# A change to a kernel

A Trainium2 kernel in raw Bass. Each change is traced through the code before it is run; then its result is given, and at the end why.

## The kernel

This version passes the check below. Lines that stand in the diff are not repeated here, as marked.

~~~python
from contextlib import ExitStack
import concourse.bass as bass
from concourse import mybir
P = 128
F32 = mybir.dt.float32
F32R = mybir.dt.float32r
BF16 = mybir.dt.bfloat16
ACT = mybir.ActivationFunctionType
ALU = mybir.AluOpType
AX_X = mybir.AxisListType.X
# ... lines 11 to 28 stand in the diff
    w1: bass.AP,
    bn1_g: bass.AP,
    bn1_b: bass.AP,
    bn1_m: bass.AP,
    bn1_v: bass.AP,
    router_w: bass.AP,
    router_b: bass.AP,
    ew: bass.AP,
    ebn_g: bass.AP,
    ebn_b: bass.AP,
    ebn_m: bass.AP,
    ebn_v: bass.AP,
    w3: bass.AP,
    bn3_g: bass.AP,
    bn3_b: bass.AP,
    bn3_m: bass.AP,
    bn3_v: bass.AP,
    out: bass.AP,
):
    B, C1, H, W = x.shape
    C = w1.shape[0]
    C2 = w3.shape[0]
    E = router_w.shape[0]
    HW = H * W
    TAPS = ew.shape[3] * ew.shape[4]
    CENTER = TAPS // 2
    KC = C1 // P
    CO = C2 // P
    GATES = BLOCKS * E
    PARTS = 3
    NBN = 1 + E + CO
    n_chunks = B * HW // CHUNK
    n_pieces = B * HW // PIECE
    pieces_per_image = HW // PIECE
    sp_pieces = RING * pieces_per_image
    assert C == P and C1 == KC * P and C2 == CO * P and KC == 2 and CO == 2 and E == 4
    assert HW % PIECE == 0 and B * HW % CHUNK == 0 and n_chunks % PERIOD == 0 and n_chunks >= 2 * PERIOD
    assert n_pieces % sp_pieces == 0 and PIECE * RING == CHUNK * PERIOD
    x_v = x.rearrange("b (k p) h w -> b p k (h w)", p=P)
    out_v = out.rearrange("b (k p) h w -> b p k (h w)", p=P)
    ew_v = ew.rearrange("e o c h w -> o e (c h w)")
    w3_v = w3.rearrange("(j p) c -> p j c", p=P)
    ctx = ExitStack()
    with ctx:
        def sb(name, shape, dt=F32):
            return ctx.enter_context(nc.sbuf_tensor(name, shape, dt))
        def sem(name):
            return ctx.enter_context(nc.semaphore(name))
        x_ring = sb("x_ring", [P, KC, RING * PIECE])
        out_ring = sb("out_ring", [P, CO, RING * PIECE])
        x_hi = sb("x_hi", [P, 2, KC, CHUNK], F32R)
        x_lo = sb("x_lo", [P, 2, KC, CHUNK], F32R)
        tok_hi = sb("tok_hi", [P, TOK_SLOTS, CHUNK], F32R)
        tok_lo = sb("tok_lo", [P, TOK_SLOTS, CHUNK], F32R)
        y = sb("y", [P, E, CHUNK])
        acc = sb("acc", [P, E - 1, CHUNK])
        mix_hi = sb("mix_hi", [P, 2, CHUNK], F32R)
        mix_lo = sb("mix_lo", [P, 2, CHUNK], F32R)
        w1_raw = sb("w1_raw", [P, C1])
        w3_raw = sb("w3_raw", [P, CO, C])
        ew_raw = sb("ew_raw", [P, E, C * TAPS])
        rw_raw = sb("rw_raw", [E, C])
        w_scaled = sb("w_scaled", [P, KC + E + CO, P])
        wT_hi = sb("wT_hi", [P, KC + E + CO, P], F32R)
        wT_lo = sb("wT_lo", [P, KC + E + CO, P], F32R)
        router_rhs = sb("router_rhs", [P, 2, E], F32R)
        bn_g = sb("bn_g", [P, NBN])
        bn_b = sb("bn_b", [P, NBN])
        bn_m = sb("bn_m", [P, NBN])
        bn_v = sb("bn_v", [P, NBN])
        bn_root = sb("bn_root", [P, NBN])
        bn_r = sb("bn_r", [P, NBN])
        bn_t = sb("bn_t", [P, NBN])
        bn_scale = sb("bn_scale", [P, NBN])
# ... lines 103 to 109 stand in the diff
        beats = sb("beats", [P, 2 * BLOCKS, E, E])
        rank = sb("rank", G8)
        top = sb("top", [P, 2 * BLOCKS])
        second_logit = sb("second_logit", G8)
        second = sb("second", [P, 2 * BLOCKS])
        gap = sb("gap", [P, 2 * BLOCKS])
        tanh_gap = sb("tanh_gap", [P, 2 * BLOCKS])
        half_sel = sb("half_sel", G8)
        sign = sb("sign", G8)
        signed_tanh = sb("signed_tanh", G8)
# ... lines 120 to 127 stand in the diff
        ps_y = ctx.enter_context(nc.psum_tensor("ps_y", [P, 2, CHUNK], F32))
        ps_gate = ctx.enter_context(nc.psum_tensor("ps_gate", [P, 2, CHUNK], F32))
# ... lines 130 to 136 stand in the diff
        root_made = sem("root_made")
        w_folded = sem("w_folded")
        w_turned = sem("w_turned")
        w_high = sem("w_high")
        w_ready = sem("w_ready")
        x_loaded = [sem(f"x_loaded{n}") for n in range(RING)]
        out_free = [sem(f"out_free{n}") for n in range(RING)]
        x_hi_made = sem("x_hi_made")
        x_lo_made = sem("x_lo_made")
        conv_done = sem("conv_done")
        tok_silu = sem("tok_silu")
        tok_hi_made = sem("tok_hi_made")
        tok_lo_made = sem("tok_lo_made")
        router_done = sem("router_done")
        logits_read = sem("logits_read")
        gate_step = sem("gate_step")
        tanh_made = sem("tanh_made")
        part_made = sem("part_made")
        gate_turned = sem("gate_turned")
        gate_copied = sem("gate_copied")
        expert_done = sem("expert_done")
        y_made = sem("y_made")
        gate_spread = sem("gate_spread")
# ... lines 160 to 171 stand in the diff
            at = o % PERIOD * CHUNK
            return sorted({at // PIECE, (at + CHUNK - 1) // PIECE})
        def place(o):
# ... lines 175 to 194 stand in the diff
                for dst, bn1, ebn, bn3 in ((bn_v, bn1_v, ebn_v, bn3_v), (bn_g, bn1_g, ebn_g, bn3_g),
                                           (bn_b, bn1_b, ebn_b, bn3_b), (bn_m, bn1_m, ebn_m, bn3_m)):
                    sp.dma_start(dst[:, 0:1], bn1.rearrange("(p a) -> p a", a=1)).then_inc(params_in, 16)
                    sp.dma_start(dst[:, 1:1 + E], ebn.rearrange("e p -> p e")).then_inc(params_in, 16)
                    sp.dma_start(dst[:, 1 + E:NBN], bn3.rearrange("(j p) -> p j", p=P)).then_inc(params_in, 16)
            sp.dma_start(rb[:, :], router_b.rearrange("(a e) -> a e", a=1).to_broadcast([P, E])).then_inc(params_in, 16)
            sp.dma_start(w1_raw[:, :], w1).then_inc(params_in, 16)
            sp.dma_start(w3_raw[:, :, :], w3_v).then_inc(params_in, 16)
            sp.dma_start(rw_raw[:, :], router_w).then_inc(params_in, 16)
            sp.dma_start(ew_raw[:, :, :], ew_v).then_inc(params_in, 16)
            for n in range(RING):
                sp.sem_inc(out_free[n], 16)
            def load(image, k):
                ring = k % RING * PIECE
                off = k % pieces_per_image * PIECE
                sp.dma_start(x_ring[:, :, ring:ring + PIECE], x_v[image, :, :, off:off + PIECE])\
                    .then_inc(x_loaded[k % RING], 16)
            def store(image, k):
                ring = k % RING * PIECE
                off = k % pieces_per_image * PIECE
                sp.dma_start(out_v[image, :, :, off:off + PIECE], out_ring[:, :, ring:ring + PIECE])\
                    .then_inc(out_free[k % RING], 16)
            def piece(i, k, more):
                last_chunk = -(-(k + 1) * PIECE // CHUNK) - 1
                sp.wait_ge(res_added, i * (sp_pieces * PIECE // CHUNK) + (last_chunk + 1))
                store(i * RING + k // pieces_per_image, k)
                if more:
                    load(i * RING + (k + RING) // pieces_per_image, k + RING)
            for k in range(RING):
                load(0, k)
            sp_loops = n_pieces // sp_pieces
            if sp_loops > 1:
                with sp.Fori(0, sp_loops - 1) as i:
                    for k in range(sp_pieces):
                        piece(i, k, True)
            for k in range(sp_pieces):
                piece(sp_loops - 1, k, k + RING < sp_pieces)
            for n in range(RING):
                sp.wait_ge(out_free[n], 16 * (n_pieces // RING + 1))
        @block.gpsimd
        def _(pool):
            nc.gpsimd.memset(ident[:, :], 0.0).then_inc(consts_made, 1)
            nc.gpsimd.memset(ident_bf[:, :], 0.0).then_inc(consts_made, 1)
            nc.gpsimd.memset(select[:, :, :], 1.0).then_inc(consts_made, 1)
            nc.gpsimd.memset(tie[:, :, :], -TINY).then_inc(consts_made, 1)
            pool.wait_ge(consts_made, 4)
            for m in (ident, ident_bf):
                nc.gpsimd.affine_select(out=m[:, :], in_=m[:, :], compare_op=ALU.not_equal, fill=1.0, base=0,
                                        pattern=[[-1, P]], channel_multiplier=1).then_inc(consts_made, 1)
# ... lines 244 to 336 stand in the diff
            bn_done = 0
            def link(instruction):
                nonlocal bn_done
                bn_done += 1
                instruction.then_inc(bn_step, 1)
                dve.wait_ge(bn_step, bn_done)
            dve.wait_ge(params_in, 16 * 17)
            link(nc.vector.tensor_scalar(bn_t[:, :], bn_v[:, :], BN_EPS, None, ALU.add))
            dve.wait_ge(root_made, 1)
            link(nc.vector.reciprocal(bn_r[:, :], bn_root[:, :]))
            link(nc.vector.tensor_tensor(bn_t[:, :], bn_t[:, :], bn_r[:, :], ALU.mult))
            link(nc.vector.tensor_tensor(bn_t[:, :], bn_t[:, :], bn_r[:, :], ALU.mult))
            link(nc.vector.tensor_scalar(bn_t[:, :], bn_t[:, :], -0.5, 1.5, ALU.mult, ALU.add))
            link(nc.vector.tensor_tensor(bn_r[:, :], bn_r[:, :], bn_t[:, :], ALU.mult))
            link(nc.vector.tensor_tensor(bn_scale[:, :], bn_g[:, :], bn_r[:, :], ALU.mult))
            link(nc.vector.tensor_tensor(bn_t[:, :], bn_m[:, :], bn_scale[:, :], ALU.mult))
            link(nc.vector.tensor_tensor(shift[:, :], bn_b[:, :], bn_t[:, :], ALU.subtract))
            raws = [(w1_raw[:, k * P:(k + 1) * P], 0) for k in range(KC)]
            raws += [(ew_raw[:, e].rearrange("p (c t) -> p c t", t=TAPS)[:, :, CENTER], 1 + e) for e in range(E)]
            raws += [(w3_raw[:, j], 1 + E + j) for j in range(CO)]
            for m, (raw, b) in enumerate(raws):
                nc.vector.tensor_scalar(w_scaled[:, m], raw, bn_scale[:, b:b + 1], None, ALU.mult).then_inc(w_folded, 1)
            for m in range(len(raws) + 1):
                turned = ps_y[:, m % 2, 0:P] if m < len(raws) else ps_y[:, m % 2, 0:E]
                hi = wT_hi[:, m] if m < len(raws) else router_rhs[:, 0]
                lo = wT_lo[:, m] if m < len(raws) else router_rhs[:, 1]
                dve.wait_ge(w_turned, m + 1)
                nc.vector.tensor_copy(hi, turned).then_inc(w_high, 1)
# ... lines 365 to 456 stand in the diff
            pe.wait_ge(consts_made, 9)
            for m in range(KC + E + CO):
                pe.wait_ge(w_folded, m + 1)
                if m >= 2:
                    pe.wait_ge(w_ready, m - 1)
                nc.tensor.transpose(ps_y[:, m % 2, 0:P], w_scaled[:, m], ident[:, :]).then_inc(w_turned, 1)
            m = KC + E + CO
            pe.wait_ge(w_ready, m - 1)
            nc.tensor.transpose(ps_y[:, m % 2, 0:E], rw_raw[:, :], ident[0:E, 0:E]).then_inc(w_turned, 1)
            pe.wait_ge(w_ready, m + 1)
            def product(where, m0, hi, lo):
                terms = []
                for k in range(len(hi)):
                    terms += [(wT_hi[:, m0 + k], hi[k]), (wT_lo[:, m0 + k], hi[k]), (wT_hi[:, m0 + k], lo[k])]
# ... lines 471 to 544 stand in the diff
        "L0_conv_ebn_m", "L0_conv_ebn_v", "L0_conv_w3", "L0_conv_bn3_g", "L0_conv_bn3_b",
        "L0_conv_bn3_m", "L0_conv_bn3_v"]
def kernel(**inputs):
    import numpy as _np
    import concourse.bacc as _bacc
    from concourse import mybir as _mybir
    from concourse.bass_utils import run_bass_kernel_spmd as _run
    nc = _bacc.Bacc("TRN2", target_bir_lowering=False, num_devices=1)
    arrays, args = {}, []
    for name in _INS:
        a = _np.ascontiguousarray(inputs[name])
        arrays[f"in_{name}_dram"] = a
        args.append(nc.dram_tensor(f"in_{name}_dram", a.shape, _mybir.dt.from_np(a.dtype), kind="ExternalInput").ap())
    shape = inputs["x"].shape
    args.append(nc.dram_tensor("out_0_dram", shape, _mybir.dt.float32, kind="ExternalOutput").ap())
    moe_conv_kernel(nc, *args)
    r = _run(nc, [arrays], core_ids=[0])
    return r.results[0]["out_0_dram"]
~~~

## The check

Each version is built for the chip and then run in the instruction-level simulator with its race detector on. The run must end, and the outputs must be finite and agree with the reference within bounds. A version can fail by a data race, a semaphore race, a deadlock, NaN or inf, wrong values, a read of memory that it has not written, or a refusal by the build. The simulator fills memory that was never written with NaN and refuses most reads of bytes that still belong to an earlier tile.

## Change 1, to the kernel above

~~~diff
--- before.py
+++ after.py
@@ -11,18 +11,23 @@
 BN_EPS = 0.001
 CHUNK = 512
 BLOCKS = CHUNK // P
-PIECE = 1280
+PIECE = 640
 PERIOD = 10
 RING = PERIOD * CHUNK // PIECE
-LEAD = 4
 TOK_SLOTS = 5
+HEAD = 4
+LEAD = 6
+LAG = 3
 TINY = 1.1754943508222875e-38
 MIX_STEPS = 7
 MIX_MUL = [1, 2, 4, 6]
 MIX_ADD = [None, 3, 5, 7]
-GATE_OPS = ["logits", "diff", "beats", "rank", "top", "is_second", "second", "gap", "half_sel", "sign",
-            "signed_tanh", "weight", "rest", "low"]
+MIX_NEEDS = [None, 2, 4, 6]
+GATE_TURNS = [["logits", "diff", "beats", "rank", "top", "second_logit", "second"],
+              ["gap", "half_sel", "sign", "signed_tanh", "weight", "rest", "low"]]
+GATE_OPS = GATE_TURNS[0] + GATE_TURNS[1]
 GATE_AT = {name: n + 1 for n, name in enumerate(GATE_OPS)}
+PAIRS = PERIOD // 2
 def moe_conv_kernel(
     nc: bass.Bass,
     x: bass.AP,
@@ -103,7 +108,7 @@
         shift = sb("shift", [P, NBN])
         rb = sb("rb", [P, E])
         tie = sb("tie", [P, E, E])
-        raw_logits = sb("raw_logits", [P, 2, BLOCKS, E])
+        raw_logits = sb("raw_logits", [P, PAIRS, 2, BLOCKS, E])
         G8 = [P, 2 * BLOCKS, E]
         logits = sb("logits", G8)
         diff = sb("diff", [P, 2 * BLOCKS, E, E])
@@ -120,8 +125,8 @@
         weight = sb("weight", G8)
         rest = sb("rest", G8)
         gate_parts = sb("gate_parts", [P, 2 * BLOCKS, E, PARTS], BF16)
-        gates_T = sb("gates_T", [GATES * PARTS, 2, P], BF16)
-        select = sb("select", [GATES * PARTS, GATES, P], BF16)
+        gates_T = sb("gates_T", [2 * GATES * PARTS, PAIRS, P], BF16)
+        select = sb("select", [2 * GATES * PARTS, 2 * GATES, P], BF16)
         ident = sb("ident", [P, P])
         ident_bf = sb("ident_bf", [P, P], BF16)
         ps_tok = ctx.enter_context(nc.psum_tensor("ps_tok", [P, CHUNK], F32))
@@ -130,7 +135,7 @@
         ps_out = ctx.enter_context(nc.psum_tensor("ps_out", [P, CO, CHUNK], F32))
         ps_misc = ctx.enter_context(nc.psum_tensor("ps_misc", [P, CHUNK], F32))
         ps_logits = ps_misc[:, 0:BLOCKS * 2 * E].rearrange("p (b h e) -> p b h e", b=BLOCKS, h=2)
-        ps_gT = ps_misc[0:GATES * PARTS, 256:256 + P // 2].bitcast(BF16)
+        ps_gT = ps_misc[0:2 * GATES * PARTS, 256:256 + P // 2].bitcast(BF16)
         params_in = sem("params_in")
         consts_made = sem("consts_made")
         bn_step = sem("bn_step")
@@ -160,12 +165,20 @@
         mix_step = sem("mix_step")
         mix_hi_made = sem("mix_hi_made")
         mix_lo_made = sem("mix_lo_made")
-        out_done = sem("out_done")
-        out_silu = sem("out_silu")
+        out_done = [sem(f"out_done{j}") for j in range(CO)]
+        out_silu = [sem(f"out_silu{j}") for j in range(CO)]
         res_added = sem("res_added")
         block = ctx.enter_context(nc.Block())
+        def shifted(i, o, n, by):
+            return i, o + by, None if n is None else n + by
+        def exists(n):
+            return n is None or 0 <= n < n_chunks
+        def has_before(n, least):
+            return n is None or n >= least
         def count(i, o, each=1, plus=0):
             return i * (each * PERIOD) + (each * o + plus)
+        def pairs(i, o, each=1, plus=0):
+            return i * (each * PAIRS) + (each * (o // 2) + plus)
         def rounds(i, o):
             return i + o // PERIOD
         def pieces_of(o):
@@ -175,20 +188,13 @@
             at = o % PERIOD * CHUNK
             return slice(at, at + CHUNK)
         def run_steps(engine, step):
-            for s in range(-LEAD - 1, LEAD + 1):
+            for s in range(-LEAD, HEAD):
                 step(0, s, s)
-            loops = n_chunks // PERIOD - 1
-            with engine.Fori(0, loops) as i:
+            with engine.Fori(0, n_chunks // PERIOD - 1) as i:
                 for u in range(PERIOD):
-                    step(i, LEAD + 1 + u, None)
-            for s in range(n_chunks - LEAD - 1, n_chunks + 2):
+                    step(i, HEAD + u, None)
+            for s in range(n_chunks - PERIOD + HEAD, n_chunks + LAG):
                 step(s // PERIOD, s % PERIOD, s)
-        def has(n, lead):
-            return n is None or 0 <= n + lead < n_chunks
-        def later(n, lead, least):
-            return n is None or n + lead >= least
-        def has_pair(n):
-            return n is None or (n // 2 >= -1 and 2 * (n // 2) + 2 < n_chunks)
         @block.sync
         def _(sp):
             with nc.allow_non_contiguous_dma(reason="batch norm parameters, once"):
@@ -244,93 +250,104 @@
             nc.gpsimd.affine_select(out=tie[:, :, :], in_=tie[:, :, :], compare_op=ALU.is_gt, fill=0.0, base=0,
                                     pattern=[[1, E], [-1, E]], channel_multiplier=0).then_inc(consts_made, 1)
             nc.gpsimd.affine_select(out=select[:, :, :], in_=select[:, :, :], compare_op=ALU.is_ge, fill=0.0,
-                                    base=0, pattern=[[-PARTS, GATES], [0, P]], channel_multiplier=1)\
+                                    base=0, pattern=[[-PARTS, 2 * GATES], [0, P]], channel_multiplier=1)\
                 .then_inc(consts_made, 1)
             pool.wait_ge(consts_made, 8)
             nc.gpsimd.affine_select(out=select[:, :, :], in_=select[:, :, :], compare_op=ALU.is_ge, fill=0.0,
-                                    base=PARTS - 1, pattern=[[PARTS, GATES], [0, P]], channel_multiplier=-1)\
+                                    base=PARTS - 1, pattern=[[PARTS, 2 * GATES], [0, P]], channel_multiplier=-1)\
                 .then_inc(consts_made, 1)
+            def split_x(i, o, n):
+                if exists(n):
+                    pool.wait_ge(x_hi_made, count(i, o, 1, 1))
+                    nc.gpsimd.tensor_tensor(x_lo[:, o % 2], x_ring[:, :, place(o)], x_hi[:, o % 2].bitcast(F32),
+                                            ALU.subtract).then_inc(x_lo_made, 1)
+            def residual(i, o, n):
+                if exists(n):
+                    for j in range(CO):
+                        pool.wait_ge(out_silu[j], count(i, o, 1, 1))
+                    nc.gpsimd.tensor_tensor(out_ring[:, :, place(o)], out_ring[:, :, place(o)],
+                                            x_ring[:, :, place(o)], ALU.add).then_inc(res_added, 1)
             def step(i, o, n):
-                if has(n, LEAD + 1):
-                    c = o + LEAD + 1
-                    pool.wait_ge(x_hi_made, count(i, c, 1, 1))
-                    nc.gpsimd.tensor_tensor(x_lo[:, c % 2], x_ring[:, :, place(c)], x_hi[:, c % 2].bitcast(F32),
-                                            ALU.subtract).then_inc(x_lo_made, 1)
-                if has(n, -2):
-                    c = o - 2
-                    pool.wait_ge(out_silu, count(i, c, CO, CO))
-                    nc.gpsimd.tensor_tensor(out_ring[:, :, place(c)], out_ring[:, :, place(c)],
-                                            x_ring[:, :, place(c)], ALU.add).then_inc(res_added, 1)
+                at = lambda by: shifted(i, o, n, by)
+                residual(*at(-3))
+                split_x(*at(5))
             run_steps(pool, step)
         @block.scalar
         def _(act):
             act.wait_ge(bn_step, 1)
             nc.scalar.activation(bn_root[:, :], bn_t[:, :], ACT.Sqrt).then_inc(root_made, 1)
-            def step(i, o, n):
-                if has(n, -1):
-                    c = o - 1
-                    act.wait_ge(mix_step, count(i, c, MIX_STEPS, MIX_STEPS))
-                    if later(n, -1, 2):
-                        act.wait_ge(out_done, count(i, c - 2, CO, CO))
-                    nc.scalar.activation(mix_hi[:, c % 2], ps_gate[:, 1], ACT.Copy).then_inc(mix_hi_made, 1)
-                if has(n, 0):
-                    act.wait_ge(gate_turned, count(i, o, 1, 1))
-                    if later(n, 0, 2):
-                        act.wait_ge(gate_spread, count(i, o - 2, E, E))
-                    nc.scalar.activation(gates_T[:, o % 2], ps_gT, ACT.Copy).then_inc(gate_copied, 1)
-                def expert(e):
+            def high_x(i, o, n):
+                if exists(n):
+                    for ring in pieces_of(o):
+                        act.wait_ge(x_loaded[ring], rounds(i, o) * 16 + 16)
+                    if has_before(n, 2):
+                        act.wait_ge(conv_done, count(i, o - 2, 1, 1))
+                    nc.scalar.activation(x_hi[:, o % 2], x_ring[:, :, place(o)], ACT.Copy).then_inc(x_hi_made, 1)
+            def token_silu(i, o, n):
+                if exists(n):
+                    act.wait_ge(conv_done, count(i, o, 1, 1))
+                    nc.scalar.activation(ps_tok[:, :], ps_tok[:, :], ACT.Silu, bias=shift[:, 0:1]).then_inc(tok_silu, 1)
+            def high_tokens(i, o, n):
+                if exists(n):
+                    act.wait_ge(tok_silu, count(i, o, 1, 1))
+                    if has_before(n, TOK_SLOTS):
+                        act.wait_ge(expert_done, count(i, o - TOK_SLOTS, E, E))
+                    nc.scalar.activation(tok_hi[:, o % TOK_SLOTS], ps_tok[:, :], ACT.Copy).then_inc(tok_hi_made, 1)
+            def gap_tanh(i, o, n):
+                if exists(n) and o % 2 == 1:
+                    act.wait_ge(gate_step, pairs(i, o, len(GATE_OPS), GATE_AT["gap"]))
+                    nc.scalar.activation(tanh_gap[:, :], gap[:, :], ACT.Tanh, scale=0.5).then_inc(tanh_made, 1)
+            def high_gates(i, o, n):
+                if exists(n) and o % 2 == 1:
+                    act.wait_ge(gate_step, pairs(i, o, len(GATE_OPS), GATE_AT["weight"]))
+                    if has_before(n, 2):
+                        act.wait_ge(gate_turned, pairs(i, o))
+                    nc.scalar.activation(gate_parts[:, :, :, 0], weight[:, :, :], ACT.Copy).then_inc(part_made, 1)
+            def middle_gates(i, o, n):
+                if exists(n) and o % 2 == 1:
+                    act.wait_ge(gate_step, pairs(i, o, len(GATE_OPS), GATE_AT["rest"]))
+                    nc.scalar.activation(gate_parts[:, :, :, 1], rest[:, :, :], ACT.Copy).then_inc(part_made, 1)
+            def copy_gates(i, o, n):
+                if exists(n) and o % 2 == 0:
+                    act.wait_ge(gate_turned, pairs(i, o, 1, 1))
+                    nc.scalar.activation(gates_T[:, o // 2 % PAIRS], ps_gT, ACT.Copy).then_inc(gate_copied, 1)
+            def expert_silu(i, o, n, e):
+                if exists(n):
                     act.wait_ge(expert_done, count(i, o, E, e + 1))
-                    if later(n, 0, 1):
+                    if has_before(n, 1):
                         act.wait_ge(mix_step, count(i, o - 1, MIX_STEPS, MIX_MUL[e]))
                     nc.scalar.activation(y[:, e], ps_y[:, e % 2], ACT.Silu, bias=shift[:, 1 + e:2 + e])\
                         .then_inc(y_made, 1)
-                def out_half(j):
-                    c = o - 2
-                    act.wait_ge(out_done, count(i, c, CO, j + 1))
-                    for ring in pieces_of(c):
-                        act.wait_ge(out_free[ring], rounds(i, c) * 16 + 16)
-                    nc.scalar.activation(out_ring[:, j, place(c)], ps_out[:, j], ACT.Silu,
-                                         bias=shift[:, 1 + E + j:2 + E + j]).then_inc(out_silu, 1)
-                if has(n, 0):
-                    expert(0)
-                if has(n, -2):
-                    out_half(0)
-                if has(n, 0):
-                    expert(1)
-                if has(n, LEAD):
-                    c = o + LEAD
-                    act.wait_ge(conv_done, count(i, c, 1, 1))
-                    nc.scalar.activation(ps_tok[:, :], ps_tok[:, :], ACT.Silu, bias=shift[:, 0:1]).then_inc(tok_silu, 1)
-                if has(n, -2):
-                    out_half(1)
-                if has(n, LEAD):
-                    act.wait_ge(tok_silu, count(i, c, 1, 1))
-                    if later(n, LEAD, TOK_SLOTS):
-                        act.wait_ge(expert_done, count(i, c - TOK_SLOTS, E, E))
-                    nc.scalar.activation(tok_hi[:, c % TOK_SLOTS], ps_tok[:, :], ACT.Copy).then_inc(tok_hi_made, 1)
-                if has(n, 0):
-                    expert(2)
-                pair = i * (PERIOD // 2) + (o // 2 + 1)
-                if has_pair(n) and o % 2 == 1:
-                    act.wait_ge(gate_step, pair * len(GATE_OPS) + GATE_AT["weight"])
-                    if has(n, 0):
-                        act.wait_ge(gate_turned, count(i, o, 1, 1))
-                    nc.scalar.activation(gate_parts[:, :, :, 0], weight[:, :, :], ACT.Copy).then_inc(part_made, 1)
-                if has(n, LEAD + 1):
-                    c = o + LEAD + 1
-                    for ring in pieces_of(c):
-                        act.wait_ge(x_loaded[ring], rounds(i, c) * 16 + 16)
-                    if later(n, LEAD + 1, 2):
-                        act.wait_ge(conv_done, count(i, c - 2, 1, 1))
-                    nc.scalar.activation(x_hi[:, c % 2], x_ring[:, :, place(c)], ACT.Copy).then_inc(x_hi_made, 1)
-                if has_pair(n) and o % 2 == 1:
-                    act.wait_ge(gate_step, pair * len(GATE_OPS) + GATE_AT["rest"])
-                    nc.scalar.activation(gate_parts[:, :, :, 1], rest[:, :, :], ACT.Copy).then_inc(part_made, 1)
-                if has(n, 0):
-                    expert(3)
-                if has_pair(n) and o % 2 == 0:
-                    act.wait_ge(gate_step, pair * len(GATE_OPS) + GATE_AT["gap"])
-                    nc.scalar.activation(tanh_gap[:, :], gap[:, :], ACT.Tanh, scale=0.5).then_inc(tanh_made, 1)
+            def high_mix(i, o, n):
+                if exists(n):
+                    act.wait_ge(mix_step, count(i, o, MIX_STEPS, MIX_STEPS))
+                    if has_before(n, 2):
+                        for j in range(CO):
+                            act.wait_ge(out_done[j], count(i, o - 2, 1, 1))
+                    nc.scalar.activation(mix_hi[:, o % 2], ps_gate[:, 1], ACT.Copy).then_inc(mix_hi_made, 1)
+            def output_silu(i, o, n, j):
+                if exists(n):
+                    act.wait_ge(out_done[j], count(i, o, 1, 1))
+                    for ring in pieces_of(o):
+                        act.wait_ge(out_free[ring], rounds(i, o) * 16 + 16)
+                    nc.scalar.activation(out_ring[:, j, place(o)], ps_out[:, j], ACT.Silu,
+                                         bias=shift[:, 1 + E + j:2 + E + j]).then_inc(out_silu[j], 1)
+            def step(i, o, n):
+                at = lambda by: shifted(i, o, n, by)
+                output_silu(*at(-2), 0)
+                middle_gates(*at(1))
+                token_silu(*at(4))
+                expert_silu(*at(0), 0)
+                high_mix(*at(-1))
+                copy_gates(*at(0))
+                high_tokens(*at(4))
+                expert_silu(*at(0), 1)
+                expert_silu(*at(0), 2)
+                gap_tanh(*at(2))
+                high_x(*at(5))
+                expert_silu(*at(0), 3)
+                output_silu(*at(-2), 1)
+                high_gates(*at(2))
             run_steps(act, step)
         @block.vector
         def _(dve):
@@ -365,92 +382,97 @@
                 dve.wait_ge(w_high, m + 1)
                 nc.vector.tensor_tensor(lo, turned, hi.bitcast(F32), ALU.subtract).then_inc(w_ready, 1)
             dve.wait_ge(consts_made, 9)
-            def step(i, o, n):
-                pair = i * (PERIOD // 2) + (o // 2 + 1)
-                def gate(name, make, after=(), also=None):
-                    if not has_pair(n) or (GATE_AT[name] <= GATE_AT["gap"]) != (o % 2 == 0):
-                        return
-                    if after:
-                        dve.wait_ge(gate_step, pair * len(GATE_OPS) + max(GATE_AT[a] for a in after))
-                    if also:
-                        dve.wait_ge(*also)
-                    make().then_inc(gate_step, 1)
-                def mul(e):
+            all_pairs = [P, 2 * BLOCKS, E, E]
+            gate_make = {
+                "logits": lambda o: nc.vector.tensor_tensor(
+                    logits[:, :, :], raw_logits[:, o // 2 % PAIRS].rearrange("p a b e -> p (a b) e"),
+                    rb[:, :].unsqueeze(1).broadcast_to(G8), ALU.add),
+                "diff": lambda o: nc.vector.tensor_tensor(
+                    diff[:, :, :, :], logits[:, :, :].unsqueeze(2).broadcast_to(all_pairs),
+                    logits[:, :, :].unsqueeze(3).broadcast_to(all_pairs), ALU.subtract),
+                "beats": lambda o: nc.vector.tensor_tensor(
+                    beats[:, :, :, :], diff[:, :, :, :], tie[:, :, :].unsqueeze(1).broadcast_to(all_pairs), ALU.is_gt),
+                "rank": lambda o: nc.vector.tensor_reduce(rank[:, :, :], beats[:, :, :, :], AX_X, ALU.add),
+                "top": lambda o: nc.vector.tensor_reduce(top[:, :], logits[:, :, :], AX_X, ALU.max),
+                "second_logit": lambda o: nc.vector.scalar_tensor_tensor(
+                    second_logit[:, :, :], rank[:, :, :], 1.0, logits[:, :, :], ALU.is_equal, ALU.mult),
+                "second": lambda o: nc.vector.tensor_reduce(second[:, :], second_logit[:, :, :], AX_X, ALU.add),
+                "gap": lambda o: nc.vector.tensor_tensor(gap[:, :], top[:, :], second[:, :], ALU.subtract),
+                "half_sel": lambda o: nc.vector.tensor_scalar(
+                    half_sel[:, :, :], rank[:, :, :], 2.0, 0.5, ALU.is_lt, ALU.mult),
+                "sign": lambda o: nc.vector.tensor_scalar(
+                    sign[:, :, :], rank[:, :, :], -2.0, 1.0, ALU.mult, ALU.add),
+                "signed_tanh": lambda o: nc.vector.tensor_tensor(
+                    signed_tanh[:, :, :], sign[:, :, :], tanh_gap[:, :].unsqueeze(2).broadcast_to(G8), ALU.mult),
+                "weight": lambda o: nc.vector.scalar_tensor_tensor(
+                    weight[:, :, :], signed_tanh[:, :, :], 1.0, half_sel[:, :, :], ALU.add, ALU.mult),
+                "rest": lambda o: nc.vector.tensor_tensor(
+                    rest[:, :, :], weight[:, :, :], gate_parts[:, :, :, 0], ALU.subtract),
+                "low": lambda o: nc.vector.tensor_tensor(
+                    gate_parts[:, :, :, 2], rest[:, :, :], gate_parts[:, :, :, 1], ALU.subtract),
+            }
+            gate_reads = {"diff": "logits", "beats": "diff", "rank": "beats", "top": "logits", "second_logit": "rank",
+                          "second": "second_logit", "gap": "second", "half_sel": "rank", "sign": "rank",
+                          "signed_tanh": "sign", "weight": "signed_tanh", "rest": "weight", "low": "rest"}
+            def gate(i, o, n, turn):
+                if exists(n):
+                    name = GATE_TURNS[o % 2][turn]
+                    if name == "logits":
+                        dve.wait_ge(logits_read, count(i, o + 1, 1, 1))
+                    else:
+                        dve.wait_ge(gate_step, pairs(i, o, len(GATE_OPS), GATE_AT[gate_reads[name]]))
+                    if name == "signed_tanh":
+                        dve.wait_ge(tanh_made, pairs(i, o, 1, 1))
+                    if name in ("rest", "low"):
+                        dve.wait_ge(part_made, pairs(i, o, 2, 1 if name == "rest" else 2))
+                    gate_make[name](o).then_inc(gate_step, 1)
+            def read_logits(i, o, n):
+                if exists(n):
+                    dve.wait_ge(router_done, count(i, o, 1, 1))
+                    nc.vector.tensor_reduce(raw_logits[:, o // 2 % PAIRS, o % 2],
+                                            ps_logits.rearrange("p b h e -> p b e h"), AX_X, ALU.add)\
+                        .then_inc(logits_read, 1)
+            def low_tokens(i, o, n):
+                if exists(n):
+                    dve.wait_ge(tok_hi_made, count(i, o, 1, 1))
+                    nc.vector.tensor_tensor(tok_lo[:, o % TOK_SLOTS], ps_tok[:, :],
+                                            tok_hi[:, o % TOK_SLOTS].bitcast(F32), ALU.subtract)\
+                        .then_inc(tok_lo_made, 1)
+            def mul(i, o, n, e):
+                if exists(n):
                     dve.wait_ge(y_made, count(i, o, E, e + 1))
                     dve.wait_ge(gate_spread, count(i, o, E, e + 1))
                     where = acc[:, 0] if e == 0 else ps_gate[:, e % 2]
                     nc.vector.tensor_tensor(where, y[:, e], ps_gate[:, e % 2], ALU.mult).then_inc(mix_step, 1)
-                def add(e):
-                    dve.wait_ge(mix_step, count(i, o, MIX_STEPS, MIX_ADD[e] - 1))
+            def add(i, o, n, e):
+                if exists(n):
+                    dve.wait_ge(mix_step, count(i, o, MIX_STEPS, MIX_NEEDS[e]))
                     where = acc[:, e] if e < E - 1 else ps_gate[:, e % 2]
                     nc.vector.tensor_tensor(where, ps_gate[:, e % 2], acc[:, e - 1], ALU.add).then_inc(mix_step, 1)
-                rb8 = rb[:, :].unsqueeze(1).broadcast_to([P, 2 * BLOCKS, E])
-                gate("logits", lambda: nc.vector.tensor_tensor(
-                    logits[:, :, :], raw_logits[:, :, :, :].rearrange("p a b e -> p (a b) e"), rb8, ALU.add),
-                    also=(logits_read, count(i, o // 2 * 2 + 3, 1, 1)))
-                if has(n, 0):
-                    mul(0)
-                full = [P, 2 * BLOCKS, E, E]
-                gate("diff", lambda: nc.vector.tensor_tensor(
-                    diff[:, :, :, :], logits[:, :, :].unsqueeze(2).broadcast_to(full),
-                    logits[:, :, :].unsqueeze(3).broadcast_to(full), ALU.subtract), after=["logits"])
-                gate("half_sel", lambda: nc.vector.tensor_scalar(
-                    half_sel[:, :, :], rank[:, :, :], 2.0, 0.5, ALU.is_lt, ALU.mult), after=["rank"])
-                if has(n, -1):
-                    c = o - 1
-                    dve.wait_ge(mix_hi_made, count(i, c, 1, 1))
-                    nc.vector.tensor_tensor(mix_lo[:, c % 2], ps_gate[:, 1], mix_hi[:, c % 2].bitcast(F32),
+            def low_mix(i, o, n):
+                if exists(n):
+                    dve.wait_ge(mix_hi_made, count(i, o, 1, 1))
+                    nc.vector.tensor_tensor(mix_lo[:, o % 2], ps_gate[:, 1], mix_hi[:, o % 2].bitcast(F32),
                                             ALU.subtract).then_inc(mix_lo_made, 1)
-                gate("beats", lambda: nc.vector.tensor_tensor(
-                    beats[:, :, :, :], diff[:, :, :, :],
-                    tie[:, :, :].unsqueeze(1).broadcast_to(full), ALU.is_gt), after=["diff"])
-                gate("sign", lambda: nc.vector.tensor_scalar(
-                    sign[:, :, :], rank[:, :, :], -2.0, 1.0, ALU.mult, ALU.add), after=["rank"])
-                if has(n, 0):
-                    mul(1)
-                gate("rank", lambda: nc.vector.tensor_reduce(
-                    rank[:, :, :], beats[:, :, :, :], AX_X, ALU.add), after=["beats"])
-                gate("top", lambda: nc.vector.tensor_reduce(
-                    top[:, :], logits[:, :, :], AX_X, ALU.max), after=["logits"])
-                gate("signed_tanh", lambda: nc.vector.tensor_tensor(
-                    signed_tanh[:, :, :], sign[:, :, :],
-                    tanh_gap[:, :].unsqueeze(2).broadcast_to(G8), ALU.mult), after=["sign"],
-                    also=(tanh_made, pair + 1))
-                if has(n, 0):
-                    add(1)
-                gate("is_second", lambda: nc.vector.scalar_tensor_tensor(
-                    second_logit[:, :, :], rank[:, :, :], 1.0, logits[:, :, :], ALU.is_equal, ALU.mult),
-                    after=["rank"])
-                gate("weight", lambda: nc.vector.scalar_tensor_tensor(
-                    weight[:, :, :], signed_tanh[:, :, :], 1.0, half_sel[:, :, :], ALU.add, ALU.mult),
-                    after=["signed_tanh"])
-                if has(n, LEAD):
-                    c = o + LEAD
-                    dve.wait_ge(tok_hi_made, count(i, c, 1, 1))
-                    nc.vector.tensor_tensor(tok_lo[:, c % TOK_SLOTS], ps_tok[:, :],
-                                            tok_hi[:, c % TOK_SLOTS].bitcast(F32), ALU.subtract)\
-                        .then_inc(tok_lo_made, 1)
-                if has(n, 0):
-                    mul(2)
-                gate("second", lambda: nc.vector.tensor_reduce(
-                    second[:, :], second_logit[:, :, :], AX_X, ALU.add), after=["is_second"])
-                gate("rest", lambda: nc.vector.tensor_tensor(
-                    rest[:, :, :], weight[:, :, :], gate_parts[:, :, :, 0], ALU.subtract), after=["weight"],
-                    also=(part_made, pair * 2 + 1))
-                if has(n, 0):
-                    add(2)
-                    mul(3)
-                gate("gap", lambda: nc.vector.tensor_tensor(
-                    gap[:, :], top[:, :], second[:, :], ALU.subtract), after=["second"])
-                gate("low", lambda: nc.vector.tensor_tensor(
-                    gate_parts[:, :, :, 2], rest[:, :, :], gate_parts[:, :, :, 1], ALU.subtract), after=["rest"],
-                    also=(part_made, pair * 2 + 2))
-                if has(n, LEAD):
-                    dve.wait_ge(router_done, count(i, c, 1, 1))
-                    nc.vector.tensor_reduce(raw_logits[:, c % 2], ps_logits.rearrange("p b h e -> p b e h"), AX_X,
-                                            ALU.add).then_inc(logits_read, 1)
-                if has(n, 0):
-                    add(3)
+            def step(i, o, n):
+                at = lambda by: shifted(i, o, n, by)
+                gate(*at(2), 1)
+                gate(*at(2), 2)
+                low_mix(*at(-1))
+                low_tokens(*at(4))
+                mul(*at(0), 0)
+                mul(*at(0), 1)
+                gate(*at(2), 3)
+                add(*at(0), 1)
+                gate(*at(2), 4)
+                mul(*at(0), 2)
+                read_logits(*at(4))
+                add(*at(0), 2)
+                gate(*at(2), 5)
+                mul(*at(0), 3)
+                gate(*at(2), 6)
+                add(*at(0), 3)
+                gate(*at(3), 0)
             run_steps(dve, step)
         @block.tensor
         def _(pe):
@@ -471,74 +493,76 @@
                 for t, (w, v) in enumerate(terms):
                     last = nc.tensor.matmul(where, w, v, start=(t == 0), stop=(t == len(terms) - 1))
                 return last
-            def step(i, o, n):
-                if has(n, LEAD):
-                    c = o + LEAD
-                    pe.wait_ge(x_lo_made, count(i, c, 1, 1))
-                    if later(n, LEAD, 1):
-                        pe.wait_ge(tok_lo_made, count(i, c - 1, 1, 1))
-                    product(ps_tok[:, :], 0, [x_hi[:, c % 2, k] for k in range(KC)],
-                            [x_lo[:, c % 2, k] for k in range(KC)]).then_inc(conv_done, 1)
-                def expert(e):
-                    if later(n, 0, 1) or e >= 2:
+            def conv(i, o, n):
+                if exists(n):
+                    pe.wait_ge(x_lo_made, count(i, o, 1, 1))
+                    if has_before(n, 1):
+                        pe.wait_ge(tok_lo_made, count(i, o - 1, 1, 1))
+                    product(ps_tok[:, :], 0, [x_hi[:, o % 2, k] for k in range(KC)],
+                            [x_lo[:, o % 2, k] for k in range(KC)]).then_inc(conv_done, 1)
+            def router(i, o, n, turned):
+                if exists(n):
+                    pe.wait_ge(tok_lo_made, count(i, o, 1, 1))
+                    if has_before(n, 1):
+                        pe.wait_ge(logits_read, count(i, o - 1, 1, 1))
+                    if has_before(turned[2], 0):
+                        pe.wait_ge(gate_copied, pairs(turned[0], turned[1], 1, 1))
+                    for b in range(BLOCKS):
+                        at = slice(b * P, (b + 1) * P)
+                        nc.tensor.matmul(ps_logits[:, b].rearrange("p h e -> p (h e)"), tok_hi[:, o % TOK_SLOTS, at],
+                                         router_rhs[:, :, :].rearrange("p h e -> p (h e)"), start=True, stop=False)
+                        last = nc.tensor.matmul(ps_logits[:, b, 0], tok_lo[:, o % TOK_SLOTS, at],
+                                                router_rhs[:, 0], start=False, stop=True)
+                    last.then_inc(router_done, 1)
+            def turn_gates(i, o, n, routed):
+                if exists(n) and o % 2 == 0:
+                    pe.wait_ge(gate_step, pairs(i, o, len(GATE_OPS), len(GATE_OPS)))
+                    if routed[2] is None or routed[2] < n_chunks:
+                        pe.wait_ge(logits_read, count(routed[0], routed[1], 1, 1))
+                    nc.tensor.transpose(ps_gT, gate_parts[:, :, :, :].rearrange("p b e t -> p (b e t)"),
+                                        ident_bf[:, :]).then_inc(gate_turned, 1)
+            def expert(i, o, n, e):
+                if exists(n):
+                    if e >= 2 or has_before(n, 1):
                         pe.wait_ge(y_made, count(i, o, E, e - 1))
                     product(ps_y[:, e % 2], KC + e, [tok_hi[:, o % TOK_SLOTS]], [tok_lo[:, o % TOK_SLOTS]])\
                         .then_inc(expert_done, 1)
-                def spread(e):
+            def spread(i, o, n, e):
+                if exists(n):
                     if e == 0:
-                        pe.wait_ge(gate_copied, count(i, o, 1, 1))
-                        if later(n, 0, 1):
-                            pe.wait_ge(mix_step, count(i, o - 1, MIX_STEPS, MIX_ADD[2]))
-                    elif e == 1:
-                        if later(n, 0, 1):
-                            pe.wait_ge(mix_lo_made, count(i, o - 1, 1, 1))
-                    else:
+                        pe.wait_ge(gate_copied, pairs(i, o, 1, 1))
+                    if e == 0 and has_before(n, 1):
+                        pe.wait_ge(mix_step, count(i, o - 1, MIX_STEPS, MIX_ADD[2]))
+                    if e == 1 and has_before(n, 1):
+                        pe.wait_ge(mix_lo_made, count(i, o - 1, 1, 1))
+                    if e >= 2:
                         pe.wait_ge(mix_step, count(i, o, MIX_STEPS, MIX_MUL[0] if e == 2 else MIX_ADD[1]))
                     for b in range(BLOCKS):
-                        last = nc.tensor.matmul(ps_gate[:, e % 2, b * P:(b + 1) * P], select[:, b * E + e],
-                                                gates_T[:, o % 2], start=True, stop=True)
+                        last = nc.tensor.matmul(ps_gate[:, e % 2, b * P:(b + 1) * P],
+                                                select[:, (o % 2 * BLOCKS + b) * E + e],
+                                                gates_T[:, o // 2 % PAIRS], start=True, stop=True)
                     last.then_inc(gate_spread, 1)
-                def output(j):
-                    c = o - 1
-                    if j == 0:
-                        pe.wait_ge(mix_lo_made, count(i, c, 1, 1))
-                    if later(n, -1, 1):
-                        pe.wait_ge(out_silu, count(i, c - 1, CO, j + 1))
-                    product(ps_out[:, j], KC + E + j, [mix_hi[:, c % 2]], [mix_lo[:, c % 2]]).then_inc(out_done, 1)
-                if has(n, 0):
-                    pe.wait_ge(gate_step, (i * (PERIOD // 2) + (o // 2 + 1)) * len(GATE_OPS))
-                    pe.wait_ge(logits_read, count(i, o, 1, LEAD) if n is None else min(n + LEAD, n_chunks))
-                    b = o % 2 * BLOCKS
-                    nc.tensor.transpose(
-                        ps_gT, gate_parts[:, b:b + BLOCKS].rearrange("p b e t -> p (b e t)"), ident_bf[:, :])\
-                        .then_inc(gate_turned, 1)
-                    expert(0)
-                    expert(1)
-                    spread(0)
-                    spread(1)
-                if has(n, -1):
-                    output(0)
-                if has(n, 0):
-                    expert(2)
-                if has(n, LEAD):
-                    pe.wait_ge(tok_lo_made, count(i, c, 1, 1))
-                    if has(n, 0):
-                        pe.wait_ge(gate_copied, count(i, o, 1, 1))
-                    if later(n, LEAD, 1):
-                        pe.wait_ge(logits_read, count(i, c - 1, 1, 1))
-                    for b in range(BLOCKS):
-                        at = slice(b * P, (b + 1) * P)
-                        nc.tensor.matmul(ps_logits[:, b].rearrange("p h e -> p (h e)"), tok_hi[:, c % TOK_SLOTS, at],
-                                         router_rhs[:, :, :].rearrange("p h e -> p (h e)"), start=True, stop=False)
-                        last = nc.tensor.matmul(ps_logits[:, b, 0], tok_lo[:, c % TOK_SLOTS, at],
-                                                router_rhs[:, 0], start=False, stop=True)
-                    last.then_inc(router_done, 1)
-                if has(n, 0):
-                    spread(2)
-                    expert(3)
-                    spread(3)
-                if has(n, -1):
-                    output(1)
+            def output(i, o, n, j):
+                if exists(n):
+                    pe.wait_ge(mix_lo_made, count(i, o, 1, 1))
+                    if has_before(n, 1):
+                        pe.wait_ge(out_silu[j], count(i, o - 1, 1, 1))
+                    product(ps_out[:, j], KC + E + j, [mix_hi[:, o % 2]], [mix_lo[:, o % 2]]).then_inc(out_done[j], 1)
+            def step(i, o, n):
+                at = lambda by: shifted(i, o, n, by)
+                conv(*at(4))
+                expert(*at(0), 0)
+                expert(*at(0), 1)
+                turn_gates(*at(0), at(3))
+                output(*at(-2), 1)
+                expert(*at(0), 2)
+                spread(*at(0), 0)
+                spread(*at(0), 1)
+                output(*at(-1), 0)
+                expert(*at(0), 3)
+                spread(*at(0), 2)
+                router(*at(4), at(0))
+                spread(*at(0), 3)
             run_steps(pe, step)
 _INS = ["x", "L0_conv_w1", "L0_conv_bn1_g", "L0_conv_bn1_b", "L0_conv_bn1_m", "L0_conv_bn1_v",
         "L0_conv_router_w", "L0_conv_router_b", "L0_conv_ew", "L0_conv_ebn_g", "L0_conv_ebn_b",
~~~

### Trace

1. Hunks in order.
   - Constants: `PIECE` 1280→640, so `RING` = 10·512/640 = 8. `HEAD=4`, `LEAD=6`, `LAG=3`. `GATE_TURNS` splits 14 gate ops into two turns of seven; `PAIRS=5`.
   - Buffers: `raw_logits` gets 5 pair slots, `gates_T` is [96,5,128], `select` is [96,32,128], and `ps_gT` takes partitions 0:96.
   - Semaphores: `out_done` and `out_silu` become one per half j.
   - `run_steps` and the helper functions are rewritten.
   - GpSimd, ScalarE, VectorE and TensorE schedules are rewritten; the transpose now happens once per pair.

2. Loop cover. The head runs s = -6..3. The Fori runs `HEAD + u`, s = 4..n-7. The tail runs s = n-6..n+2. No trip is missing or repeated. In the Fori, o+by spans 1..18, and the last trip reaches n-20+18 = n-2, so `exists(None)` being true is sound. The lowest look-backs are `high_mix` at o-1 ≥ 3 minus 2 and `output` at o-2 ≥ 2 minus 1, both 1, so none goes negative. In the tail o may be -3; Python's floor `//` and `%` keep `place`, `rounds`, parity and `pairs` right because the period is 10.

3. Ring of 8 pieces. The ring is still 5120 columns. Does `high_x(c)` wait for data that needs a later residual? For c=0,1,2,3, K=0,1,2,3 and piece K-8 ends in chunk c-9; for c=4 it is c-10. At step s, c=s+5, so residual(s-4) is needed. GpSimd issues it in step s-1 and its inputs are ScalarE's `output_silu` of step s-2. It closes. The asserts now want the batch to divide by 8; the batch size is not printed, so no verdict rests on it.

4. Gate order on VectorE. Pair p has chunks 2p and 2p+1. `gate(*at(3), 0)` issues logits at the end of step 2p-3, diff..second run in step 2p-2, gap at its end, and half_sel..low in step 2p-1. That is exactly `GATE_OPS` order, so `gate_step` reaches 14p+1..14p+14 in turn. Logits wait `logits_read` ≥ 2p+2; `read_logits(s+4)` at s=2p-3 is chunk 2p+1, earlier in the same step. First trip: s=-3, wait 2, chunks 0 and 1 read at s=-4 and -3.
   Operands read beyond the awaited name (logits for second_logit, top for gap, half_sel for weight) have smaller indices. Overwrites of rank, logits and diff come after `gate_step` waits on VectorE that cover their readers: signed_tanh waits for sign (14p+10), second for second_logit (14p+6).

5. Cross-engine gate buffers. `tanh_gap` for pair p is written after 14p+8, past signed_tanh of p-1. `gap` of p+1 follows signed_tanh(p), which waited for `tanh_made` p+1. `gate_parts[...,0]` waits `gate_turned` ≥ p, the transpose of pair p-1; `[...,1]` follows on the same queue, and `low` waits `part_made` 2p+2. The transpose waits 14p+14, which carries both ScalarE parts. `weight` and `rest` are rewritten only after low(p). Closed.

6. Deadlock question: low sits before add(3) in VectorE's step s (odd), and its `middle_gates` is in ScalarE's step s+1. There it follows only `output_silu(s-1,0)`, which needs `output(s-1,0)`, issued by TensorE in step s and needing `low_mix(s-1)`, third in VectorE's step s. Nothing in ScalarE's step s awaits low or add(3) of step s: `high_mix` takes add(3) of step s-1. Not a cycle.
   The other tight one is rest before mul(3), waiting `high_gates` at ScalarE's step end. Ahead lie `expert_silu(s,3)` (expert 3 needs `y_made` 4s+2) and `output_silu(s-2,1)`, whose matmuls precede expert 2 and need `out_silu[1]` from step s-1. Weight has already issued. No loop.
   signed_tanh precedes add(1), and spread 3 needs add(1); `gap_tanh` needs only expert_silu 0..2 ahead of it, so it moves.

7. Even step: `copy_gates` needs turn_gates(s), which needs low from step s-1 and `logits_read` s+4, from read_logits in step s-1. conv(s+4) ahead needs x_lo from GpSimd's step s-1 and tok_lo(s+3) from VectorE's step s-1. spread 0 then needs the copy; spread 1 needs low_mix(s-1), fed by high_mix, which precedes copy_gates. It flows.

8. Shared bank `ps_misc`. The Trainium skill's PSUM page counts even two engines' reads of one bank and quadrant as a collision. Order per step: the transpose waits `logits_read` through chunk s+3, all routers so far; the copy follows `gate_turned`; router(s+4) waits `gate_copied` s//2+1; VectorE reads after `router_done`. At s=-4..-1 `has_before(turned[2], 0)` skips the copy, and no transpose exists yet. In the tail, at s=n-4 the wait is chunk n-1; at s=n-2 it is skipped, but every read is done. So the transpose's clearing of bits meets no open router group.

9. `gates_T` lost its `gate_spread` wait. Slot p%5 is rewritten for pair p+5 after `gate_turned` p+6, a transpose issued after the spreads of chunk 2p+1. The TensorE page says matmuls complete in program order, so those reads are over.

10. Other PSUM and SBUF reuse. ps_gate bank 0: spread 0 waits add(2) of s-1 (value 5), spread 2 waits mul(0). Bank 1: spread 1 waits mix_lo(s-1), spread 3 waits 3. ps_y: expert e waits 4s+e-1, so the same bank's previous silu is done. ps_out half j waits `out_silu[j]` ≥ o. mix_hi waits both `out_done[j]` ≥ o-1, correct now that TensorE issues half 1 a step after half 0. tok slot c-5 = s-1: expert_done 4s, closed. x_hi slot: conv_done of c-2.

11. Shapes. The transpose input is 8·4·3 = 96 columns, output [96,128] bf16 = 64 words, cols 256..319 of one bank; even unit-step runs. `select` keeps 3g ≤ p ≤ 3g+2 for 32 gates; spread picks (o%2·4+b)·4+e, matching raw_logits' (a b) e order. Contraction over 96 partitions agrees on both operands. Growth is about 5.3 KB per partition; TAPS is not printed, and at nine taps the visible buffers stay some 25 KB under 208 KiB.

12. Semaphores: twelve more or fewer names; each is raised by one queue, and every split counter is waited with each=1.

13. Forecast: a pass. The riskiest new access is the paired transpose in the bank of the router logits, closed by `pe.wait_ge(gate_copied, pairs(turned[0], turned[1], 1, 1))` and the `logits_read` wait in `turn_gates`. What remains open is the unprinted batch size against the new divisibility assert.

Verdict before the run: it passes the check (chance of passing: 86 in 100).

### Result

The version passed the check.

## Why change 1 passed

A near version deadlocked:

~~~text
DeadlockException: Deadlock detected!
simulate(): machine quiescent with 12 timeline(s) still parked — deadlock:
  Core 0: ACT waits for SP, SP waits for PL, PL waits for ACT.
  The program has branches, so an instruction said to be still to come may never run.
  Core 0: ACT is stuck at I-745 (EventSemaphore, just before kernel.py:285): x_loaded0 (Sem108) is 16 and must be >= 32. SP I-98 (DMACopy, kernel.py:216) would add 16, but comes 3 instructions after I-4174, where SP is stuck; 8 more instructions would add to it.
[cut]
~~~

From that version to this one:

~~~diff
--- before.py
+++ after.py
@@ -12,5 +12,5 @@
 CHUNK = 512
 BLOCKS = CHUNK // P
-PIECE = 1280
+PIECE = 640
 PERIOD = 10
 RING = PERIOD * CHUNK // PIECE
@@ -345,5 +345,5 @@
                 expert_silu(*at(0), 2)
                 gap_tanh(*at(2))
-                high_x(*at(6))
+                high_x(*at(5))
                 expert_silu(*at(0), 3)
                 output_silu(*at(-2), 1)
~~~

The riskiest place is how early `high_x` asks for a recycled piece of `x_ring`. It waits for `x_loaded`. The reload is issued after `sp.wait_ge(res_added, ...)`, and `residual` waits for both `out_silu` halves. ScalarE is in order, so `high_x(*at(5))` must need only outputs issued earlier on ScalarE.

With `PIECE = 640`, chunk c needs residual c-9 or c-10. At c = s+5 that is at latest s-4, whose `output_silu` ran in step s-2.

The near version breaks this. Chunk 10 is taken at step 4 by `high_x(*at(6))`. It waits for `x_loaded0` to reach 1·16+16 = 32, as the message prints. With 1280-column pieces, piece 0 ends in chunk 2, so the reload needs `res_added` ≥ 3. Chunk 2's second half is `output_silu(*at(-2), 1)` of the same step 4, which stands after `high_x`. That gives ACT → SP → PL → ACT as reported; the exact SP and PL waits are likely, since the message is cut.

By the count, either edit alone opens the loop: 1280 with `at(5)` needs at latest s-3, and 640 with `at(6)` also s-3, issued in step s-1 (not run). The rule is from the code; strict FIFO on ScalarE is the Trainium skill's PSUM page.

On a chip. No chip run of this version is shown, and a pass in the simulator leaves that open.

The trace in hindsight. Step 3 decided it: its c-9 and c-10 recount correctly, and it traces the very loop the near version falls into, though step 13 ranks the shared `ps_misc` bank as riskier.

Step 12's "twelve more or fewer names" is wrong: ten are added, four `x_loaded`, four `out_free`, one `out_done` and one `out_silu`. Step 6's "needs only expert_silu 0..2 ahead of it" is also wrong: in an odd step `output_silu(*at(-2), 0)`, `token_silu`, `high_mix` and `high_tokens` stand ahead too. None of them waits for `signed_tanh` of that step, so the conclusion holds.

The pass settles the open batch doubt (B a multiple of 8) and the space estimate in step 11, which rested on unprinted TAPS.

To carry over. When a change alters a ring's piece size or how far ahead an engine reads it, compute which chunk's output frees the needed piece, and check that the in-order engine issues that output before the wait, not later in the same step.
